# A change to a kernel

A Trainium2 kernel in raw Bass for eight cores. Each change is traced through the code before it is run; then its result is given, and at the end why.

## The inputs

From the reference program:

~~~python
kernel_name = 'mk_prb_d2_jaxref_r8_879a21'
~~~

The reference program's inputs, by name, type and shape, before any split over the cores:

~~~text
L0_attn_inputs: float32 [4, 512, 512]
L0_attn_conv_w: float32 [3, 512, 384]
L0_attn_conv_b: float32 [384]
L0_attn_wq: float32 [128, 16, 64]
L0_attn_bq: float32 [16, 64]
L0_attn_wk: float32 [128, 16, 64]
L0_attn_bk: float32 [16, 64]
L0_attn_wv: float32 [128, 16, 64]
L0_attn_bv: float32 [16, 64]
L0_attn_wo: float32 [16, 64, 128]
L0_attn_bo: float32 [128]
L0_attn_proj_w: float32 [128, 512]
L0_attn_proj_b: float32 [512]
L0_ffn_W_base: float32 [512, 512]
L0_ffn_b_base: float32 [512]
L0_ffn_W_router: float32 [8, 512]
L0_ffn_A_stack: float32 [8, 16, 512]
L0_ffn_B_stack: float32 [8, 512, 16]
L1_attn_wq: float32 [512, 512]
L1_attn_bq: float32 [512]
L1_attn_wk: float32 [512, 512]
L1_attn_bk: float32 [512]
L1_attn_wv: float32 [512, 512]
L1_attn_bv: float32 [512]
L1_attn_wl: float32 [512, 512]
L1_attn_bl: float32 [512]
L1_ffn_qweight_gu: uint32 [64, 2752]
L1_ffn_qzeros_gu: uint32 [4, 344]
L1_ffn_scales_gu: float32 [4, 2752]
L1_ffn_g_idx_gu: int32 [512]
L1_ffn_qweight_down: uint32 [172, 512]
L1_ffn_qzeros_down: uint32 [10, 64]
L1_ffn_scales_down: float32 [10, 512]
L1_ffn_g_idx_down: int32 [1376]
~~~

## The kernel

This version passes the check below. Parts that the changes do not touch are left out, as marked.

~~~python
import math
from contextlib import ExitStack
import concourse.bass as bass
from concourse import mybir
F32 = mybir.dt.float32
BF16 = mybir.dt.bfloat16
U32 = mybir.dt.uint32
U16 = mybir.dt.uint16
U8 = mybir.dt.uint8
I32 = mybir.dt.int32
ALU = mybir.AluOpType
ACT = mybir.ActivationFunctionType
AX_X = mybir.AxisListType.X
P = 128
CORES = 8
BATCH, SEQ, D = 4, 512, 512
L = BATCH * SEQ // CORES
HALVES = SEQ // L
NT = L // P
KD = D // P
EPS = 1e-5
TAPS = 3
# ... lines 23 to 26 left out
HG = 4
# ... lines 28 to 30 left out
ORDER = tuple((hg, b) for first in range(0, NHG - 2) for hg, b in ((first, 0), (first, 1))) + tuple((hg, b) for b in range(NBLK) for hg in range(NHG - 2, NHG))
# ... lines 32 to 50 left out
H1, DH1 = 32, 16
N_W1 = 3 * KD * D
STAGE = 92 * 1024
KEYS_AT = 32768 + 4096 + 4096 + 16384
QPARTS = (0, 0, 0, 1, 1, 2)
KPARTS = (0, 1, 2, 0, 1, 0)
KS = len(QPARTS) * DH1
HPT = P // DH1
NQ = D // P
NQK = 2 * NQ
TPG = 4
NG = P // TPG
NCH = NT
HB = NG // 2
OB = 4
OA = NG // OB
INTER = 1376
FT = -(-INTER // P)
NPACK = 8
G_GU, G_D = D // P, INTER // P
GU_COLS = 2 * FT * P
GU_ROW = GU_COLS + GU_COLS // NPACK
D_ROW = D + D // NPACK
N_INDEX = KD + FT
C_SHIFT, C_LOW, C_ONES, C_GROUP, C_WRAPPED, N_CONTROL = N_INDEX, N_INDEX + 1, N_INDEX + 2, N_INDEX + 3, N_INDEX + 4, N_INDEX + 5
B_CONV, B_Q, B_K, B_V, B_O, B_Q1, B_K1 = 0, 3, 11, 19, 27, 28, 32
N_BF = 36
def spread(ap, n):
    return ap.unsqueeze(2).broadcast_to([ap.shape[0], ap.shape[1], n])
def by_place(ap):
    return ap.rearrange("p (c q g) -> p c q g", q=TPG, g=NG)
def by_token(ap):
    return ap.rearrange("p (c g q) -> p c q g", q=TPG, g=NG)
def carrier_of(nc, ctx, name):
    s = ctx.enter_context(nc.semaphore(name))
    return lambda eng: eng.sem_inc(s, 1)
SIZE = {F32: 4, BF16: 2, U32: 4, I32: 4}
SBUF_FIRST = 16512
class Sbuf:
    def __init__(self, nc):
        self.nc, self.next = nc, SBUF_FIRST
    def __call__(self, name, shape, dt, offset):
        return self.nc.alloc_sbuf_tensor_at(name, shape, dt, offset=offset)
    def bytes_of(self, shape, dt):
        return -(-math.prod(shape[1:]) * SIZE[dt] // 32) * 32
    def small(self, name, shape, dt=F32):
        t = self(name, shape, dt, self.next)
        self.next += self.bytes_of(shape, dt)
        return t
    def room(self, size):
        first = self.next
        self.next += size
        return first
    def row(self, offset, shapes):
        made = []
        for name, shape, dt in shapes:
            made.append(self(name, shape, dt, offset))
            offset += self.bytes_of(shape, dt)
        return made
def layer0(nc, ctx, at, ps, x, w_conv_in, w_rest_in, bias_f, proj_b, base_b, ident, ident_bf, causal, iota8,
           w1_in, gu_packed_in, gu_table, gu_zeros, index_rows, d_packed_in, d_table, index_in, keep):
    x1, idf, w_conv, xin, w1, gu, idx, w1_loaded, w, dpk, sh, bf = (keep[n] for n in "x1 idf w_conv xin w1 gu idx w1_loaded w_rest dpk sh bf".split())
    def sem(name):
        return ctx.enter_context(nc.semaphore(name))
    sb = at.small
    pk, zt = at.row(at.stage + KEYS_AT, (("pk", [P, KD, GU_COLS // 4], U32), ("zt", [P, 2, GU_COLS // 4], U32)))
    xT, conv, kh, prob, probT, qh, vh, a, har, hT, brow = at.row(at.stage, (
        ("xT", [P, KD, LC], F32), ("conv", [P, 3, L], F32), ("kh", [P, NPAIR, 2, L], F32), ("prob", [P, 3, HG * P], F32),
        ("probT", [P, 2, HG * P], F32), ("qh", [P, NPAIR, L], F32), ("vh", [P, NBLK, H0 * DH0], F32), ("a", [P, L], F32),
        ("har", [P, NT, AR], F32), ("hT", [P, L], F32), ("brow", [P, D], F32)))
    o, brow2, neg = at.row(at.stage + KEYS_AT + 6 * GU_COLS, (("o", [P, NPAIR, L], F32), ("brow2", [P, D], F32), ("neg", [P, HG * P], BF16)))
    tab, = at.row(at.stage + 4 * (KD * LC + 3 * L + 2 * NPAIR * L), (("tab", [P, GU_COLS // 2], F32),))
    ir, near, same, chosen = at.row(at.stage + 4 * (KD * LC + 3 * L + 2 * NPAIR * L + 3 * HG * P + 2 * HG * P + NPAIR * L), (
        ("ir", [P, P], I32), ("near", [P, P], F32), ("same", [P, P], F32), ("chosen", [P, P], F32)))
    idb = sb("idb", [P, P], BF16)
    io8 = sb("io8", [P, NT * NE])
# ... lines 127 to 130 left out
    sums = sb("sums", [P, 3, HG])
# ... lines 132 to 137 left out
    rmx = sb("rmx", [P, NT])
    rp = sb("rp", [P, NT, NE])
    rs = sb("rs", [P, NT])
    top = sb("top", [P, NT, 8])
    topi = sb("topi", [P, NT, 8], U32)
    topf = sb("topf", [P, NT, 8])
    wsel = sb("wsel", [P, NT, 2])
    eq = sb("eq", [P, 2, NT, NE])
    comb = sb("comb", [P, NT, NE])
    MM, SC, PT, AV, BASE = 0, 2, 4, 5, 6
    CONV = (MM, MM + 1, BASE)
    XT = SC
# ... lines 150 to 158 left out
    index_chain, index_ready, gu_nib, gu_z_turned, gu_z_split, gu_sum = (
        sem(n) for n in "index_chain index_ready gu_nib gu_z_turned gu_z_split gu_sum".split())
# ... lines 161 to 177 left out
    SELECTED = 2
    GROUPS = ((0, 512), (512, 1024), (1024, GU_COLS // 2))
    CHOICE = ((XT, XT + 1, XT + 2, XT + 3), (MM, MM + 1, BASE, BASE + 1), (XT, XT + 1, XT + 2, XT + 3))
# ... lines 181 to 188 left out
    gi, shift_gu, low, ones = sh[:, 0:N_INDEX], *(sh[:, n:n + 1].bitcast(U32) for n in (C_SHIFT, C_LOW, C_ONES))
# ... lines 190 to 192 left out
    def gu_turned(dve, k):
        z = gu[:, k, GU_COLS:GU_ROW].bitcast(U32)
        dve.wait_ge(gu_in[k], 16)
        dve.tensor_scalar(z, z, ones, None, ALU.bitwise_xor).then_inc(gu_z_turned, 1)
    def gu_split(dve, k):
        zv = gu[:, k, GU_COLS:GU_ROW].bitcast(U32).rearrange("p (b n) -> p b n", b=2 * FT)
# ... lines 199 to 204 left out
    def gu_summed(dve, k):
# ... lines 206 to 208 left out
        dve.tensor_tensor(v, v, zt[:, k % 2, :].bitcast(U16), ALU.add).then_inc(gu_sum, 1)
    def gu_scaled(dve, k, half):
        c = slice(half * GU_COLS // 2, (half + 1) * GU_COLS // 2)
# ... lines 212 to 215 left out
        dve.scalar_tensor_tensor(v, pk[:, k, :].bitcast(U8)[:, c], 16.0, v, ALU.subtract, ALU.mult).then_inc(gu_made, 1)
    keep["gu_steps"] = (gu_nibbles, gu_turned, gu_split, gu_summed, gu_scaled)
    def mm_bank(use, hg=0):
        n = {"q": 3 * hg + (hg > 0), "k": 3 * hg + 1 + (hg > 0), "v": 3 * hg + 2 + (hg > 0), "ar": 3, "hT": 3 * NHG + 1, "wo": 3 * NHG + 2}[use]
        return MM + n % 2
    def tile_rows(t):
        return min(P, LC - t * P)
    def on_sync(sp):
# ... lines 224 to 229 left out
        sp.dma_start(idf[:], ident).then_inc(ident_in, 16)
        sp.dma_start(w_conv[:, 0:CONV_LOAD], w_conv_in[:, 0:CONV_LOAD]).then_inc(conv_in[0], 16)
        for n in range(1, N_CONV_LOADS):
            c = slice(n * CONV_LOAD, (n + 1) * CONV_LOAD)
            sp.dma_start(w_conv[:, c], w_conv_in[:, c]).then_inc(conv_in[n], 16)
            packed(n - 1)
        sp.dma_start(bf[:], bias_f).then_inc(const_in, 16)
# ... lines 237 to 239 left out
        def rest(n):
            c = slice(*REST_LOADS[n])
# ... lines 242 to 250 left out
        for n in range(3):
            c = slice(n * KD * D, (n + 1) * KD * D)
            sp.dma_start(w1[:, c], w1_in[:, c]).then_inc(w1_loaded[n], 16)
# ... lines 254 to 257 left out
    def on_pool(pool):
# ... lines 259 to 263 left out
        def gather(k):
            first, table = (GU_COLS, gu_zeros) if k < SELECTED else (0, gu_table)
            pool.indirect_dma_start(gu[:, k, first:GU_ROW], None, table, bass.IndirectOffsetOnAxis(idx[:, k:k + 1], 0)).then_inc(gu_in[k], 16)
# ... lines 267 to 272 left out
        for n, c in enumerate((slice(0, 1), slice(1, NTC))):
# ... lines 274 to 281 left out
        for s in range(STEPS):
            pool.wait_ge(rsum_ready, s + 1)
            pv = prob[:, s % 3, :].rearrange("p (h k) -> p h k", h=HG)
            pool.tensor_tensor(pv, pv, spread(rsum[:, s % 3, :], P), ALU.mult).then_inc(prob_ready, 1)
            if s == S_RESIDUAL:
                pool.wait_ge(brow_in, 32)
                pool.tensor_tensor(brow[:], brow[:], brow2[:], ALU.add).then_inc(brow_ready, 1)
                pool.wait_ge(brow_ready, 1)
                pool.wait_ge(res_in, 16)
            if S_RESIDUAL <= s < S_RESIDUAL + NT:
                t = s - S_RESIDUAL
                pool.tensor_tensor(x1[:, t, :], x1[:, t, :], brow[:], ALU.add).then_inc(res_ready, 1)
# ... lines 294 to 307 left out
    def on_act(act):
        def spread_out(n):
            first, end = GROUPS[n]
            for r in range(KD):
                c = r % 2 * GU_COLS // 2
                act.wait_ge(group_full, KD * n + r + 1)
                act.activation(gu[:, r // 2, c + first:c + end], ps[:, CHOICE[n][r], 0:end - first], ACT.Copy).then_inc(group_out, 1)
        def bias(col, r=slice(0, P)):
            return bf[r, col:col + 1]
        def queries(hg):
            act.wait_ge(q_full, hg + 1)
            for hp in range(2):
                act.activation(qh[:, 2 * hg + hp, :], ps[:, mm_bank("q", hg), hp * L:(hp + 1) * L], ACT.Identity,
                               bias=bias(B_Q + 2 * hg + hp)).then_inc(q_ready, 1)
        def even_keys(hg):
            act.wait_ge(k_full, hg + 1)
            r = slice(0, DH0)
            for hp in range(2):
                act.activation(kh[r, 2 * hg + hp, 0, :], ps[r, mm_bank("k", hg), hp * L:(hp + 1) * L], ACT.Identity,
                               bias=bias(B_K + 2 * hg + hp, r)).then_inc(k_even_ready, 1)
        def exps(s):
# ... lines 329 to 331 left out
            for h in range(HG):
                e = act.activation(prob[:, s % 3, h * P:(h + 1) * P], ps[:, SC + s % 2, h * P:(h + 1) * P], ACT.Exp,
                                   bias=nmx[:, s % 3, h:h + 1], scale=DH0 ** -0.5, accum_out=sums[:, s % 3, h:h + 1])
            e.then_inc(exp_done, 1)
        def outputs(s):
            hg, b = ORDER[s]
            act.wait_ge(av_done, s + 1)
            c = slice(0, L) if s < PAIRED else slice(b * P, (b + 1) * P)
            for hp in range(2):
                act.activation(o[:, 2 * hg + hp, c], ps[:, AV, hp * L + c.start:hp * L + c.stop], ACT.Identity,
                               bias=bias(B_V + 2 * hg + hp)).then_inc(o_ready, 1)
# ... lines 343 to 347 left out
        def projected(t):
            act.wait_ge(wo_done, t + 1)
            act.activation(a[:, t * P:(t + 1) * P], ps[:, mm_bank("wo"), t * P:(t + 1) * P], ACT.Identity, bias=bias(B_O)).then_inc(a_ready, 1)
        for k in range(0, KD, 2):
            act.wait_ge(xt_done, k + 1)
            act.activation(xT[:, k, :], ps[:, XT + k, 0:LC], ACT.Copy).then_inc(xT_act, 1)
        spread_out(2)
        act.wait_ge(const_in, 16 * N_CONST)
        for m in range(3):
            act.wait_ge(conv_full, m + 1)
            act.activation(conv[:, m, :], ps[:, CONV[m], 0:L], ACT.Identity, bias=bias(B_CONV + m)).then_inc(conv_ready, 1)
# ... lines 359 to 362 left out
        act.activation(har[:], ps[:, mm_bank("ar"), 0:NT * AR].rearrange("p (t n) -> p t n", t=NT), ACT.Copy).then_inc(har_ready, 1)
        queries(1)
        even_keys(1)
        for s in range(STEPS + 3):
# ... lines 367 to 374 left out
            if s == S_ADAPTERS:
                act.wait_ge(hT_full, 1)
                act.activation(hT[:], ps[:, mm_bank("hT"), 0:L], ACT.Copy).then_inc(hT_ready, 1)
# ... lines 378 to 384 left out
    def on_dve(dve):
        def norm():
# ... lines 387 to 393 left out
            def guarded(first, end, n):
                dve.wait_ge(mv_done, end)
                dve.tensor_scalar(veps[:, first:end], mv[:, first:end, 1], EPS, None, ALU.add).then_inc(ve_ready, 1)
# ... lines 397 to 405 left out
            for t in range(NTC):
                v = xin[0:tile_rows(t), t, :]
                dve.wait_ge(rstd_ready, min(t, 1) + 1)
                dve.tensor_scalar(v, v, mv[0:tile_rows(t), t, 0:1], rstd[0:tile_rows(t), t:t + 1], ALU.subtract, ALU.mult).then_inc(xn_ready, 1)
        def choose():
# ... lines 411 to 419 left out
            dve.scalar_tensor_tensor(chosen[:], near[:], wrapped, same[:], ALU.is_equal, ALU.add).then_inc(choice_chain, 1)
# ... lines 421 to 435 left out
        def odd_keys(hg):
            dve.wait_ge(k_full, hg + 1)
            r = slice(DH0, P)
            for hp in range(2):
                dve.tensor_scalar(kh[r, 2 * hg + hp, 1, :], ps[r, mm_bank("k", hg), hp * L:(hp + 1) * L],
                                  bf[r, B_K + 2 * hg + hp:B_K + 2 * hg + hp + 1], None, ALU.add).then_inc(k_odd_ready, 1)
# ... lines 442 to 471 left out
        def router_combine():
# ... lines 473 to 476 left out
            for j in range(2):
                e = dve.tensor_tensor(eq[:, j, :, :], eq[:, j, :, :], spread(wsel[:, :, j], NE), ALU.mult)
            chain(12, e)
            chain(R_STEPS, dve.tensor_tensor(comb[:], eq[:, 0, :, :], eq[:, 1, :, :], ALU.add))
        def router_weigh():
            for t in range(NT):
                hv = har[:, t, 0:ER].rearrange("p (e r) -> p e r", e=NE)
                dve.scalar_tensor_tensor(hv, hv, LORA_SCALE, spread(comb[:, t, :], RANK), ALU.mult, ALU.mult).then_inc(comb_ready, 1)
        ROUTER = (router_shift, router_probs, router_top, router_share, router_combine, router_weigh)
        def maxes(s):
            dve.wait_ge(sc_full, s + 1)
            dve.tensor_reduce(mx[:, s % 3, :], ps[:, SC + s % 2, :].rearrange("p (h k) -> p h k", h=HG), AX_X, ALU.max).then_inc(mx_ready, 1)
# ... lines 489 to 491 left out
            dve.tensor_scalar(nmx[:, s % 3, :], mx[:, s % 3, :], -DH0 ** -0.5, None, ALU.mult).then_inc(nmx_ready, 1)
        def recips(s):
# ... lines 494 to 496 left out
            dve.reciprocal(rsum[:, s % 3, :], sums[:, s % 3, :]).then_inc(rsum_ready, 1)
# ... lines 498 to 502 left out
        def tile_sum(t):
            dve.wait_ge(base_full, t + 1)
            dve.wait_ge(res_ready, NT)
            dve.tensor_tensor(x1[:, t, :], ps[:, BASE + t, :], x1[:, t, :], ALU.add).then_inc(x1_ready, 1)
            dve.wait_ge(x1_ready, t + 1)
            dve.bn_stats(keep["stats1"][:, t, :], x1[:, t, :]).then_inc(st1_done, 1)
        def tile_moments(t):
# ... lines 510 to 513 left out
            dve.tensor_scalar(keep["veps1"][:, t:t + 1], keep["mv1"][:, t, 1:2], EPS, None, ALU.add).then_inc(keep["ve1_ready"], 1)
# ... lines 515 to 518 left out
        for k in range(1, KD, 2):
            dve.wait_ge(xt_done, k + 1)
            dve.tensor_copy(xT[:, k, :], ps[:, XT + k, 0:LC]).then_inc(xT_dve, 1)
# ... lines 522 to 538 left out
        for s in range(STEPS + 3):
# ... lines 540 to 553 left out
            if s in S_ROUTER:
                ROUTER[S_ROUTER.index(s)]()
    def on_pe(pe):
        def transposes_in():
            for t in range(NTC):
                pe.wait_ge(xn_ready, t + 1)
                for k in range(KD):
                    r = tile_rows(t)
                    last = pe.transpose(ps[:, XT + k, t * P:t * P + r], xin[0:r, t, k * P:(k + 1) * P], idf[0:r, 0:r])
                    if t == NTC - 1:
                        last.then_inc(xt_done, 1)
        def scales_chosen(n):
            first, end = GROUPS[n]
            for r in range(KD):
                own = slice(P // KD * r, P // KD * r + G_GU)
                pe.matmul(ps[:, CHOICE[n][r], 0:end - first], chosen[own, :], tab[own, first:end], start=True, stop=True).then_inc(group_full, 1)
        def convolution():
            for j in range(TAPS):
                for k in range(KD):
# ... lines 573 to 580 left out
                    first, end = j + k == 0, j == TAPS - 1 and k == KD - 1
                    for m in range(3):
                        last = pe.matmul(ps[:, CONV[m], 0:L], w_conv[:, c + m * W:c + (m + 1) * W], xT[:, k, j:j + L], start=first, stop=end)
# ... lines 584 to 624 left out
        def tokens(t):
            return slice(1 + t * P, 1 + (t + 1) * P)
        def project_ar():
# ... lines 628 to 630 left out
            for t in range(NT):
                for k in range(KD):
                    last = pe.matmul(ps[:, mm_bank("ar"), t * AR:(t + 1) * AR], xT[:, k, tokens(t)], w[:, R_AR + k * AR:R_AR + (k + 1) * AR],
                                     start=(k == 0), stop=(k == KD - 1))
            last.then_inc(ar_full, 1)
        def base(t):
            pe.wait_ge(rest_in[4], 16)
            for k in range(KD):
                last = pe.matmul(ps[:, BASE + t, :], xT[:, k, tokens(t)], w[:, R_BASE + k * D:R_BASE + (k + 1) * D], start=(k == 0), stop=False, skip_group_check=True)
            if t == NT - 1:
                last.then_inc(base_read, 1)
        def scores(s):
# ... lines 643 to 649 left out
            bank = ps[:, SC + s % 2, :]
            pe.matmul(bank, idb[:], neg[:], start=True, stop=False, skip_group_check=True)
            for hp in range(2):
                last = pe.matmul(bank[:, hp * 2 * P:(hp + 1) * 2 * P], qh[:, 2 * hg + hp, b * P:(b + 1) * P],
                                 kh[:, 2 * hg + hp, :, b * P:(b + 1) * P], start=False, stop=(hp == 1), skip_group_check=True)
            last.then_inc(sc_full, 1)
        def transposes(s):
# ... lines 657 to 659 left out
            for h in range(HG):
                last = pe.transpose(ps[:, PT, h * P:(h + 1) * P], prob[:, s % 3, h * P:(h + 1) * P], idf[:])
            last.then_inc(tr_full, 1)
        def weighted(s):
# ... lines 664 to 671 left out
            for h in range(HG):
                r, c = DH0 * (h % 2), h // 2 * L + b * P
                last = pe.matmul(ps[r:r + DH0, AV, c:c + P], vh[:, b, (hg * HG + h) * DH0:(hg * HG + h + 1) * DH0],
                                 probT[:, s % 2, h * P:(h + 1) * P], start=True, stop=True, skip_group_check=True)
            last.then_inc(av_done, 1)
        def out_proj(hg, c, evacuated):
# ... lines 678 to 681 left out
            for hp in range(2):
                n = 2 * hg + hp
                last = pe.matmul(ps[:, mm_bank("wo"), c], w[:, R_WO + n * W:R_WO + (n + 1) * W], o[:, n, c], start=(n == 0), stop=(n == NPAIR - 1), skip_group_check=True)
            if hg == NHG - 1:
                last.then_inc(wo_done, 1)
        def added(t):
            pe.wait_ge(a_ready, t + 1)
            pe.matmul(ps[:, BASE + t, :], a[:, t * P:(t + 1) * P], w[:, R_PROJ:R_PROJ + D], start=False, stop=True, skip_group_check=True).then_inc(base_full, 1)
        def adapters(t):
            pe.wait_ge(hT_ready, 1)
            pe.wait_ge(rest_in[6], 16)
            pe.matmul(ps[:, BASE + t, :], hT[:, t * P:(t + 1) * P], w[:, R_B:R_B + D], start=False, stop=False, skip_group_check=True)
        def adapters_turned():
            pe.wait_ge(comb_ready, NT)
            pe.wait_ge(k_even_ready, 2 * NHG)
            pe.wait_ge(k_odd_ready, 2 * NHG)
            for t in range(NT):
                last = pe.transpose(ps[:, mm_bank("hT"), t * P:(t + 1) * P], har[:, t, 0:ER], idf[:])
# ... lines 700 to 716 left out
        for s in range(STEPS + 3):
# ... lines 718 to 724 left out
            if s in S_BASE:
                base(S_BASE.index(s))
            if s == S_ADAPTERS:
                adapters_turned()
                out_proj(0, slice(0, L), NBLK)
            if s == STEPS:
                out_proj(1, slice(0, L), PAIRED)
            if s == STEPS + 1:
                for t in range(NT):
                    adapters(t)
                out_proj(NHG - 2, slice(0, P), PAIRED + 2)
                out_proj(NHG - 1, slice(0, P), PAIRED + 4)
# ... lines 737 to 739 left out
            if s == STEPS + 2:
                out_proj(NHG - 2, slice(P, L), PAIRED + 6)
            if 3 <= s:
                weighted(s - 3)
        out_proj(NHG - 1, slice(P, L), PAIRED + 8)
        added(1)
    return on_sync, on_pool, on_act, on_dve, on_pe
def layer1(nc, ctx, at, ps, bias_f, bv1, d_table, qk_dram, out, keep):
    x1, idf, w1, gu, d, idx, mv, w1_loaded, dpk, sh, bf = (keep[n] for n in "x1 idf w1 gu d idx mv1 w1_loaded dpk sh bf".split())
    def sem(name):
        return ctx.enter_context(nc.semaphore(name))
    sb = at.small
    NH = 4
    third = 4 * KD * D
# ... lines 754 to 765 stand in the diff
    mx, sm, rs = at.row(at.stage + 32768 + 4096, (("mx1", [P, NCH, NG], F32), ("sm1", [P, NCH, NG], F32), ("rs1", [P, NCH, NG], F32)))
# ... lines 767 to 791 stand in the diff
    def placed(c, k):
        return xT[:, k:k + 2, c * P:(c + 1) * P].rearrange("p k (q g) -> p k q g", q=TPG)
    def turned_in(c, k):
        return ps[:, XT[c][k // 2], 0:2 * P].rearrange("p (k g q) -> p k q g", k=2, g=NG)
    def on_sync(sp):
        sp.dma_start(bvb[:], bass.AP(bv1.tensor, 0, [[0, P], [1, D]])).then_inc(const_in, 16)
        for u in range(NQK):
            sp.wait_ge(s_["lo_ready"], u + 1)
            sp.dma_start(qk_dram[u // NQ, u % NQ].rearrange("w p t -> p w t"), qk3[:, u, :, :]).then_inc(qk_out[u // NQ], 16)
            if u % NQ == NQ - 1:
                n, dst, parts = ((0, qb, QPARTS), (1, kb, KPARTS))[u // NQ]
                sp.wait_ge(qk_out[n], 16 * NQ)
                for place, part in enumerate(parts):
                    src = bass.AP(qk_dram.tensor, (n * NQ * 3 + part) * P * L, [[HPT * L, DH1], [3 * P * L, NQ], [1, HPT * L]])
                    own = dst[place:KS:len(parts), :, :].rearrange("p (u h) t -> p u (h t)", h=HPT)
                    sp.dma_start(own, src).then_inc(qk_in, 16)
        for t in range(NT):
            sp.wait_ge(s_["y_done"], t + 1)
            sp.dma_start(out[t * P:(t + 1) * P, :], x1[:, t, :]).then_inc(out_out, 16)
        sp.wait_ge(out_out, 16 * NT)
    def on_pool(pool):
        def gather(n):
            pool.indirect_dma_start(d[:, n, :], None, d_table, bass.IndirectOffsetOnAxis(idx[:, KD + n:KD + n + 1], 0)).then_inc(d_in, 16)
# ... lines 815 to 908 stand in the diff
            dve.wait_ge(keep["rstd_ready1"], t + 1)
            dve.tensor_scalar(xn[:, t, :].rearrange("p (b r) -> p b r", b=NPACK), x1[:, t, :].rearrange("p (r b) -> p b r", b=NPACK),
                              mv[:, t, 0:1], rstd[:, t:t + 1], ALU.subtract, ALU.mult).then_inc(s_["xn_ready1"], 1)
        def rest(u):
            dve.wait_ge(s_["hi_ready"], u + 1)
            if u >= 2:
                dve.wait_ge(s_["lo_ready"], u - 1)
            dve.scalar_tensor_tensor(rf[:, u % 2, :], ps[:, QK[u // 2], u % 2 * L:(u % 2 + 1) * L], bf[:, B_Q1 + u:B_Q1 + u + 1], qk3[:, u, 0, :], ALU.add, ALU.subtract).then_inc(s_["r_ready"], 1)
        def value_rows(c):
            dve.wait_ge(const_in, 16)
            dve.wait_ge(s_["v_full1"], c + 1)
            dve.wait_ge(s_["qk_full"], NQ // 2)
# ... lines 921 to 933 stand in the diff
                g = slice(hf * HB, (hf + 1) * HB)
                v = ps[:, SC + hf, :].rearrange("p (g t) -> p g t", t=H1)
                dve.tensor_reduce(mx[:, c, g], v, AX_X, ALU.max).then_inc(s_["mx_ready1"], 1)
            for hf in range(2):
                g = slice(hf * HB, (hf + 1) * HB)
                v = ps[:, SC + hf, :].rearrange("p (g t) -> p g t", t=H1)
                dve.wait_ge(s_["mx_ready1"], 2 * c + 2)
                dve.tensor_tensor(S[:, c, g, :], v, spread(mx[:, c, g], H1), ALU.subtract).then_inc(s_["sub_ready"], 1)
        def sums(c):
            dve.wait_ge(s_["exp_ready"], c + 1)
            dve.tensor_reduce(sm[:, c, :], S[:, c, :, :], AX_X, ALU.add).then_inc(s_["sum_ready"], 1)
            dve.wait_ge(s_["sum_ready"], c + 1)
            dve.reciprocal(rs[:, c, :], sm[:, c, :]).then_inc(s_["rs_ready"], 1)
# ... lines 947 to 966 stand in the diff
            dve.tensor_scalar(v, v, shift, low, ALU.logical_shift_right, ALU.bitwise_and).then_inc(s_["d_nib"], 1)
        def d_prepared():
            dve.wait_ge(d_in, 16 * FT)
            z, half = d[:, :, D:D_ROW].bitcast(U32), D // NPACK
            dve.tensor_scalar(z, z, ones, None, ALU.bitwise_xor).then_inc(s_["d_z_turned"], 1)
            dve.wait_ge(s_["d_z_turned"], 1)
            dve.wait_ge(s_["lo_ready"], NQK)
            dve.tensor_scalar(dzt[:, :, 0:half], z, low, None, ALU.bitwise_and).then_inc(s_["d_z_split"], 1)
        def d_summed():
            z, half = d[:, :, D:D_ROW].bitcast(U32), D // NPACK
# ... lines 977 to 979 left out
            v = dpk[:].rearrange("p n c -> p (n c)").bitcast(U16)
            dve.tensor_tensor(v, v, dzt[:].rearrange("p n c -> p (n c)").bitcast(U16), ALU.add).then_inc(s_["d_sum"], 1)
        def d_scaled(n):
            dve.wait_ge(s_["d_sum"], 1)
            v = d[:, n, 0:D]
            dve.scalar_tensor_tensor(v, dpk[:, n, :].bitcast(U8), 16.0, v, ALU.subtract, ALU.mult).then_inc(s_["d_made"], 1)
        def gated(m):
            b = m % 2
            dve.wait_ge(s_["th_done"], m + 1)
            dve.scalar_tensor_tensor(gs[:, b, :], th[:, b, :], 1.0, ps[:, MM + b, 0:L], ALU.add, ALU.mult).then_inc(s_["gs_done"], 1)
            dve.wait_ge(s_["gs_done"], m + 1)
            if m >= NH:
                dve.wait_ge(s_["down_done"], m - NH + 1)
            dve.tensor_tensor(by_token(h[:, m % NH, :]), by_place(gs[:, b, :]), by_place(ps[:, MM + b, L:2 * L]), ALU.mult).then_inc(s_["h_ready"], 1)
        tile_sum, tile_moments = keep["tile_steps"]
        norm(0)
        tile_sum(1)
        tile_moments(1)
        norm(1)
        nibbles, turned, split, summed, scaled = keep["gu_steps"]
        for k in LATE:
            nibbles(dve, k)
            turned(dve, k)
            split(dve, k)
            summed(dve, k)
# ... lines 1005 to 1012 stand in the diff
                value_rows(0)
        value_rows(1)
        gated(0)
# ... lines 1016 to 1023 stand in the diff
                gated(m)
            for f, c in before.get(m, ()):
                f(c)
            if 2 < m + 1 < FT:
                d_scaled(m + 1)
            for f, c in after.get(m, ()):
                f(c)
        for t in range(NT):
            dve.wait_ge(s_["down_done"], FT + t)
            dve.wait_ge(s_["x1c_ready"], NCH)
            v = x1[:, t, :].rearrange("p (i b) -> p b i", b=2)
            dve.scalar_tensor_tensor(v, ps[:, ACC + t, :].rearrange("p (b i) -> p b i", b=2), 0.5, v, ALU.mult, ALU.add).then_inc(s_["y_done"], 1)
    def on_pe(pe):
        def transposes_in(c):
            pe.wait_ge(s_["xn_ready1"], c + 1)
            for k in range(KD):
                last = pe.transpose(ps[:, XT[c][k // 2], k % 2 * P:(k % 2 + 1) * P], xn[:, c, k * P:(k + 1) * P], idf[:])
# ... lines 1041 to 1049 stand in the diff
            for k in range(KD):
                if u == 0:
                    input_ready(t, k)
                c = (u // NQ * KD + k) * D + u % NQ * P
                first = u % 2 * L + t * P
                last = pe.matmul(ps[:, QK[u // 2], first:first + P], w1[:, c:c + P], xT[:, k, t * P:(t + 1) * P], start=(k == 0), stop=(k == KD - 1), skip_group_check=True)
            if t == NCH - 1 and u % 2:
                last.then_inc(s_["qk_full"], 1)
        def project_v(c):
            pe.wait_ge(w1_loaded[2], 16)
            for k in range(KD):
                n = (2 * KD + k) * D
                last = pe.matmul(ps[:, V[c], :], xT[:, k, c * P:(c + 1) * P], w1[:, n:n + D], start=(k == 0), stop=(k == KD - 1))
            last.then_inc(s_["v_full1"], 1)
        def scores(c):
            pe.wait_ge(qk_in, 16 * (len(QPARTS) + len(KPARTS)))
            if c > 0:
                pe.wait_ge(s_["sub_ready"], 2 * c)
            for g in range(NG):
                for q in range(TPG):
                    t = c * P + NG * q + g
                    col = (g % HB) * H1
                    last = pe.matmul(ps[32 * q:32 * q + 32, SC + g // HB, col:col + H1], qb[:, :, t], kb[:, :, t],
# ... lines 1073 to 1102 stand in the diff
            if m < 2:
                pe.wait_ge(s_["y_ready"], 1)
                if m == 1:
                    pe.wait_ge(s_["r_ready"], 2)
            else:
                pe.wait_ge(s_["h_ready"], m - 1)
            for up in range(2):
                for k in range(KD):
                    last = pe.matmul(ps[:, MM + m % 2, up * L:(up + 1) * L], gu_tile(m, k, up), xT[:, k, :], start=(k == 0), stop=(k == KD - 1))
            last.then_inc(s_["gu_full"], 1)
        def down(n):
            if n == 0:
                pe.wait_ge(s_["r_ready"], NQK)
            pe.wait_ge(s_["h_ready"], n + 1)
            pe.wait_ge(s_["d_made"], n + 1)
            for t in range(NT):
                last = pe.matmul(ps[:, ACC + t, :], h[:, n % NH, t * P:(t + 1) * P], d[:, n, 0:D], start=(n == 0), stop=(n == FT - 1), skip_group_check=True)
                if t == NT - 1 or n == FT - 1:
                    last.then_inc(s_["down_done"], 1)
        for c in range(NCH):
            transposes_in(c)
            for u in range(NQK):
                project_qk(u, c)
# ... lines 1126 to 1133 stand in the diff
                weighted(M_WEIGHTED.index(m))
            if m >= LAG:
                down(m - LAG)
        for n in range(FT - LAG, FT):
            down(n)
    return on_sync, on_pool, on_act, on_dve, on_pe
def block_kernel(nc, x, w_conv_in, w_rest_in, bias_f, proj_b, base_b, w1_in, bv1, gu_packed_in, gu_table, gu_zeros, index_rows, d_packed_in, d_table, index_in,
                 ident, ident_bf, causal, iota8, out):
    qk_dram = nc.dram_tensor("qk_dram", [2, NQ, 3, P, L], BF16, kind="Internal").ap()
    with ExitStack() as ctx:
        at = Sbuf(nc)
        keep = {"x1": at.small("x1", [P, NT, D]), "idf": at.small("idf", [P, P]), "gu": at.small("gu", [P, KD, GU_ROW]),
                "idx": at.small("idx", [P, N_INDEX], U32), "sh": at.small("sh", [P, N_CONTROL], I32),
                "stats1": at.small("stats1", [P, NT, 6]), "mv1": at.small("mv1", [P, NT, 2]), "veps1": at.small("veps1", [P, NT]), "rstd1": at.small("rstd1", [P, NT]), "dpk": at.small("dpk", [P, FT, D // 4], U32), "bf": at.small("bf", [P, N_BF])}
        at.w1 = at.room(4 * N_W1)
        keep["w_conv"], keep["xin"] = at.row(at.w1, (("w_conv", [P, N_CONV], F32), ("xin", [P, NTC, D], F32)))
        keep["w1"] = at("w1", [P, N_W1], F32, at.w1)
        at.rest = at.room(max(4 * N_REST, 4 * FT * (D_ROW + D // 4)))
        keep["w_rest"], keep["d"] = at("w_rest", [P, N_REST], F32, at.rest), at("d", [P, FT, D_ROW], F32, at.rest)
        at.stage = at.room(STAGE)
        keep["d_in"] = ctx.enter_context(nc.semaphore("d_in"))
        keep["w1_loaded"] = [ctx.enter_context(nc.semaphore(f"w1_loaded{n}")) for n in range(3)]
        for n in ("gu_made", "dpk_in", "base_full", "st1_done", "ve1_ready", "rstd_ready1"):
            keep[n] = ctx.enter_context(nc.semaphore(n))
        ps = ctx.enter_context(nc.psum_tensor("ps", [P, 8, 512], F32))
        first_layer = layer0(nc, ctx, at, ps, x, w_conv_in, w_rest_in, bias_f, proj_b, base_b, ident, ident_bf, causal, iota8,
                             w1_in, gu_packed_in, gu_table, gu_zeros, index_rows, d_packed_in, d_table, index_in, keep)
        second_layer = layer1(nc, ctx, at, ps, bias_f, bv1, d_table, qk_dram, out, keep)
# ... lines 1162 to 1198 left out
def kernel(**inputs):
# ... lines 1200 to 1204 left out
    w_rest = np.concatenate([
        a["L0_attn_wq"].reshape(W, H0 * DH0), a["L0_attn_wk"].reshape(W, H0 * DH0), a["L0_attn_wv"].reshape(W, H0 * DH0),
        tiles(np.concatenate([a["L0_ffn_A_stack"].reshape(ER, D).T, a["L0_ffn_W_router"].T], 1)), tiles(a["L0_ffn_W_base"].T),
        tiles(a["L0_attn_wo"].reshape(H0 * DH0, W)), a["L0_attn_proj_w"],
        a["L0_ffn_B_stack"].transpose(0, 2, 1).reshape(ER, D)], 1)
    by_d = lambda w: np.ascontiguousarray(w.reshape(-1, HPT, DH1, *w.shape[1:]).swapaxes(1, 2)).reshape(w.shape)
    bias_f = np.concatenate([a[n].reshape(-1, P).T for n in (
        "L0_attn_conv_b", "L0_attn_bq", "L0_attn_bk", "L0_attn_bv", "L0_attn_bo")]
        + [by_d(a[n]).reshape(-1, P).T for n in ("L1_attn_bq", "L1_attn_bk")], 1)
    by_nibble = np.arange(D).reshape(D // NPACK, NPACK).T.reshape(-1)
    wv1 = a["L1_attn_wv"].reshape(H1, DH1, D).transpose(1, 0, 2).reshape(D, D)
    bv1 = a["L1_attn_bv"].reshape(H1, DH1).T.reshape(D)
    w1 = np.concatenate([tiles(w.T[by_nibble]) for w in (by_d(a["L1_attn_wq"]), by_d(a["L1_attn_wk"]), wv1)], 1)
# ... lines 1218 to 1221 left out
    index = np.concatenate([a["L1_ffn_g_idx_gu"][by_nibble], padded(a["L1_ffn_g_idx_down"], 0)[rows]]).reshape(-1, P).T
    index = np.concatenate([index, control], 1).astype(np.int32)
# ... lines 1224 to 1233 left out
    shared = {
        "w_conv_in": tiles(a["L0_attn_conv_w"].reshape(TAPS * D, 3 * W)), "w_rest_in": w_rest, "bias_f": bias_f,
        "proj_b": a["L0_attn_proj_b"], "base_b": a["L0_ffn_b_base"], "w1_in": w1, "bv1": bv1,
        "gu_packed_in": words(np.concatenate([gu_bytes, gu_bytes], 0).reshape(P, -1)), "gu_table": gu_table, "gu_zeros": gu_zeros, "index_rows": index_rows,
        "d_packed_in": words(d_bytes.reshape(P, -1)), "d_table": d_table, "index_in": index,
        "ident": np.eye(P, dtype=np.float32), "ident_bf": np.eye(P).astype(ml_dtypes.bfloat16),
        "causal": np.tile(above, (1, HG)), "iota8": np.tile(np.arange(NE, dtype=np.float32), (P, NT)),
# ... lines 1241 to 1250 left out
~~~

## The check

Each version is built for the chip and then run in the instruction-level simulator with its race detector on. The run must end, and the outputs must be finite and agree with the reference within bounds. A version can fail by a data race, a semaphore race, a deadlock, NaN or inf, wrong values, a read of memory that it has not written, or a refusal by the build. The simulator fills memory that was never written with NaN and refuses most reads of bytes that still belong to an earlier tile.

## Change 1, to the kernel above

~~~diff
--- before.py
+++ after.py
@@ -754,12 +754,10 @@
     yf, vT = at.row(at.w1, (("yf", [P, NCH, D], F32), ("vT", [P, NCH, D], F32)))
     S, = at.row(at.w1 + third, (("S", [P, NCH, NG, H1], F32),))
     th, gs, h = at.row(at.w1 + 2 * third, (("th", [P, 2, L], F32), ("gs", [P, 2, L], F32), ("h", [P, NH, L], F32)))
-    vb, xT, xn, qb, kb, vp3, qk3 = at.row(at.stage, (
-        ("vb", [P, NCH, NG, 2, TPG, 2, DH1], BF16), ("xT1", [P, KD, L], F32), ("xn1", [P, NT, D], F32),
-        ("qb", [KS, H1, L], BF16), ("kb", [KS, H1, L], BF16), ("vp3", [P, NCH, NG, 3, DH1], BF16), ("qk3", [P, NQK, 3, L], BF16)))
-    pp, osb = at.row(at.stage + KEYS_AT - 16384, (("pp", [P, NCH, 3, NG * H1], BF16), ("osb", [P, OA, OB, H1], F32)))
-    T, cx, ct = at.row(at.stage + KEYS_AT + 16384 + 6144, (
-        ("T", [P, NCH, NG * H1], F32), ("cx", [P, OA * TPG, DH1], F32), ("ct", [P, NCH // 2, DH1, H1], F32)))
+    T, ct = at.row(at.stage, (("T", [P, NCH, NG * H1], F32), ("ct", [P, NCH, DH1, H1], F32)))
+    xT, xn, qb, kb, qk3 = at.row(at.stage + 32768, (
+        ("xT1", [P, KD, L], F32), ("xn1", [P, NT, D], F32),
+        ("qb", [KS, H1, L], BF16), ("kb", [KS, H1, L], BF16), ("qk3", [P, NQK, 3, L], BF16)))
     dzt = at("dzt", [P, FT, D // 4], U32, at.rest + 4 * FT * D_ROW)
     rf = at("rf", [P, 2, L], F32, at.rest + 4 * FT * D_ROW)
     bvb = at("bvb", [P, D], F32, at.stage + STAGE - 4 * D)
@@ -767,25 +765,22 @@
     veps = keep["veps1"]
     rstd = keep["rstd1"]
     MM, ACC, SC, OUT = 0, 2, 4, 6
-    TR = SC
     XT, QK, V = ((OUT, SC), (SC + 1, OUT)), (MM + 1, ACC, ACC + 1, SC), (MM, OUT + 1)
     carry = carrier_of(nc, ctx, "carrier1")
     const_in, qk_in, out_out = sem("const1_in"), sem("qk_in"), sem("out_out")
     qk_out = [sem("q_out"), sem("k_out")]
     d_in = keep["d_in"]
-    names = ("zeroed1 xn_ready1 xt_done1 xT_act1 xT_dve1 "
+    names = ("xn_ready1 xt_done1 xT_act1 "
              "qk_full v_full1 hi_ready r_ready mid_ready lo_ready y_ready sc_full1 mx_ready1 sub_ready exp_ready "
-             "vT_ready vh_ready vr_ready vm_ready vl_ready v_hm_placed v_l_placed sum_ready rs_ready p_ready T_ready ph_ready T_rest pm_ready pl_ready "
-             "av_done1 o_ready1 otr_full cx_ready ct_ready x1c_ready gu_full th_done gs_done h_ready down_done y_done "
+             "vT_ready sum_ready rs_ready p_ready T_ready "
+             "av_done1 ct_ready x1c_ready gu_full th_done gs_done h_ready down_done y_done "
              "d_nib d_z_turned d_z_split d_sum d_made")
     s_ = {n: sem(n) for n in names.split()}
-    def v_view(c):
-        return vT[:, c, :].rearrange("p (d g) -> p g d", g=NG)
     def gu_tile(m, k, up):
         c = (2 * m + up) * P
         return gu[:, k, c:c + P]
     shift, low, ones = (sh[:, n:n + 1].bitcast(U32) for n in (C_SHIFT, C_LOW, C_ONES))
-    M_SCORES, M_WEIGHTED, M_TURNED = (3, 4), (7, 8), (8, 9)
+    M_SCORES, M_WEIGHTED = (4, 5), (7, 8)
     LATE = (KD - 1,)
     LAG = 3
     D_SECOND = 4 * R_WO // (4 * D_ROW)
@@ -815,94 +810,49 @@
         def last_qk(u):
             pool.wait_ge(s_["mid_ready"], u + 1)
             pool.tensor_tensor(qk3[:, u, 2, :], rf[:, u % 2, :], qk3[:, u, 1, :], ALU.subtract).then_inc(s_["lo_ready"], 1)
-        def v_rest(c):
-            pool.wait_ge(s_["vh_ready"], c + 1)
-            pool.tensor_tensor(v_view(c), v_view(c), vp3[:, c, :, 0, :], ALU.subtract).then_inc(s_["vr_ready"], 1)
-        def v_last(c):
-            pool.wait_ge(s_["vm_ready"], c + 1)
-            pool.tensor_tensor(vp3[:, c, :, 2, :], v_view(c), vp3[:, c, :, 1, :], ALU.subtract).then_inc(s_["vl_ready"], 1)
         def normalise(c):
             pool.wait_ge(s_["rs_ready"], c + 1)
             pool.tensor_tensor(S[:, c, :, :], S[:, c, :, :], spread(rs[:, c, :], H1), ALU.mult).then_inc(s_["p_ready"], 1)
-        def last_part(c):
-            pool.wait_ge(s_["pm_ready"], c + 1)
-            pool.tensor_tensor(pp[:, c, 2, :], T[:, c, :], pp[:, c, 1, :], ALU.subtract).then_inc(s_["pl_ready"], 1)
         def context(c):
             pool.wait_ge(s_["ct_ready"], c + 1)
             v = x1[:, c, :].rearrange("p (h d) -> p h d", d=DH1)
-            pool.tensor_tensor(v, v, ct[:, 0, :, :].rearrange("p d h -> p h d"), ALU.add).then_inc(s_["x1c_ready"], 1)
+            pool.tensor_tensor(v, v, ct[:, c, :, :].rearrange("p d h -> p h d"), ALU.add).then_inc(s_["x1c_ready"], 1)
         pool.wait_ge(keep["base_full"], NT)
         for n in range(D_SECOND, FT):
             gather(n)
         for u in range(NQK):
-            g = slice(u % NQ * (NG // NQ), (u % NQ + 1) * (NG // NQ))
-            pool.memset(vb[:, u // NQ, g].rearrange("p g n q w d -> p (g n q w d)").bitcast(U32), 0).then_inc(s_["zeroed1"], 1)
-        for u in range(NQK):
             last_qk(u)
-        for c in range(NCH):
-            v_rest(c)
-        for c in range(NCH):
-            v_last(c)
-        for f, c in ((normalise, 0), (normalise, 1), (last_part, 0), (last_part, 1), (context, 0), (context, 1)):
+        for f, c in ((normalise, 0), (normalise, 1), (context, 0), (context, 1)):
             f(c)
     def on_act(act):
-        def qk_parts(u):
+        def qk_high(u):
             act.wait_ge(s_["qk_full"], u // 2 + 1)
             act.activation(qk3[:, u, 0, :], ps[:, QK[u // 2], u % 2 * L:(u % 2 + 1) * L], ACT.Identity, bias=bf[:, B_Q1 + u:B_Q1 + u + 1]).then_inc(s_["hi_ready"], 1)
+        def qk_mid(u):
             act.wait_ge(s_["r_ready"], u + 1)
             act.activation(qk3[:, u, 1, :], rf[:, u % 2, :], ACT.Copy).then_inc(s_["mid_ready"], 1)
-        def v_first(c):
-            act.wait_ge(s_["vT_ready"], c + 1)
-            act.activation(vp3[:, c, :, 0, :], v_view(c), ACT.Copy).then_inc(s_["vh_ready"], 1)
-        def v_mid(c):
-            act.wait_ge(s_["vr_ready"], c + 1)
-            act.activation(vp3[:, c, :, 1, :], v_view(c), ACT.Copy).then_inc(s_["vm_ready"], 1)
-        def place_l(c):
-            act.wait_ge(s_["vl_ready"], c + 1)
-            act.wait_ge(s_["zeroed1"], NQK)
-            for q in range(TPG):
-                r = slice(32 * q, 32 * q + 32)
-                last = act.activation(vb[r, c, :, 1, q, 0, :], vp3[r, c, :, 2, :], ACT.Copy)
-            last.then_inc(s_["v_l_placed"], 1)
         def exps(c):
             act.wait_ge(s_["sub_ready"], 2 * c + 2)
             v = S[:, c, :, :].rearrange("p g t -> p (g t)")
             act.activation(v, v, ACT.Exp, scale=DH1 ** -0.5).then_inc(s_["exp_ready"], 1)
-        def prob_hi(c):
-            act.wait_ge(s_["T_ready"], c + 1)
-            act.wait_ge(s_["sc_full1"], NCH)
-            act.activation(pp[:, c, 0, :], T[:, c, :], ACT.Copy).then_inc(s_["ph_ready"], 1)
-        def prob_mid(c):
-            act.wait_ge(s_["T_rest"], c + 1)
-            act.activation(pp[:, c, 1, :], T[:, c, :], ACT.Copy).then_inc(s_["pm_ready"], 1)
-        def o_copy(c):
-            act.wait_ge(s_["av_done1"], c + 1)
-            if c > 0:
-                act.wait_ge(s_["otr_full"], c)
-            for hf in range(2):
-                act.activation(osb[:, :, 2 * hf:2 * hf + 2, :].rearrange("p a b h -> p b a h"),
-                               ps[:, OUT + hf, :].rearrange("p (b a h) -> p b a h", b=2, h=H1), ACT.Copy).then_inc(s_["o_ready1"], 1)
         def gate_tanh(m):
             act.wait_ge(s_["gu_full"], m + 1)
             if m >= 2:
                 act.wait_ge(s_["gs_done"], m - 1)
             act.activation(th[:, m % 2, :], ps[:, MM + m % 2, 0:L], ACT.Tanh, scale=0.5).then_inc(s_["th_done"], 1)
-        for c, k in ((0, 0), (0, 2), (1, 0)):
+        for c, k in ((0, 0), (0, 2), (1, 0), (1, 2)):
             act.wait_ge(s_["xt_done1"], 2 * c + k // 2 + 1)
             act.activation(placed(c, k), turned_in(c, k), ACT.Copy).then_inc(s_["xT_act1"], 1)
+        qk_high(0)
         for u in range(NQK):
-            qk_parts(u)
-        v_first(0)
-        gate_tanh(0)
-        v_first(1)
-        v_mid(0)
-        gate_tanh(1)
-        v_mid(1)
-        at = {2: ((place_l, 0),), 3: ((place_l, 1), (exps, 0)), 4: ((exps, 1),), 5: ((prob_hi, 0), (prob_mid, 0)), 6: ((prob_hi, 1), (prob_mid, 1)), 7: ((o_copy, 0),), 8: ((o_copy, 1),)}
+            if u + 1 < NQK:
+                qk_high(u + 1)
+            qk_mid(u)
+        at = {M_SCORES[0]: (exps, 0), M_SCORES[1]: (exps, 1)}
         for m in range(FT):
-            if m > 1:
-                gate_tanh(m)
-            for f, c in at.get(m, ()):
+            gate_tanh(m)
+            if m in at:
+                f, c = at[m]
                 f(c)
     def on_dve(dve):
         def norm(t):
@@ -921,13 +871,6 @@
             dve.tensor_tensor(yf[:, c, :], ps[:, V[c], :], bvb[:], ALU.add).then_inc(s_["y_ready"], 1)
             dve.wait_ge(s_["y_ready"], c + 1)
             dve.transpose(vT[:, c, :], yf[:, c, :]).then_inc(s_["vT_ready"], 1)
-        def place_hm(c):
-            dve.wait_ge(s_["vm_ready"], c + 1)
-            dve.wait_ge(s_["zeroed1"], NQK)
-            for q in range(TPG):
-                r = slice(32 * q, 32 * q + 32)
-                last = dve.tensor_copy(vb[r, c, :, 0, q, :, :], vp3[r, c, :, 0:2, :])
-            last.then_inc(s_["v_hm_placed"], 1)
         def max_sub(c):
             dve.wait_ge(s_["sc_full1"], c + 1)
             for hf in range(2):
@@ -947,20 +890,9 @@
         def turn(c):
             dve.wait_ge(s_["p_ready"], c + 1)
             dve.transpose(T[:, c, :], S[:, c, :, :].rearrange("p g t -> p (g t)")).then_inc(s_["T_ready"], 1)
-        def prob_rest(c):
-            dve.wait_ge(s_["ph_ready"], c + 1)
-            dve.tensor_tensor(T[:, c, :], T[:, c, :], pp[:, c, 0, :], ALU.subtract).then_inc(s_["T_rest"], 1)
         def fold(c):
-            dve.wait_ge(s_["otr_full"], c + 1)
-            if c > 0:
-                dve.wait_ge(s_["ct_ready"], c)
-            for hf in range(2):
-                v = ps[:, TR + hf, :].rearrange("p (n w d) -> p n d w", w=2, d=DH1)
-                dve.tensor_reduce(cx[:, hf * HB:(hf + 1) * HB, :], v, AX_X, ALU.add).then_inc(s_["cx_ready"], 1)
-            dve.wait_ge(s_["cx_ready"], 2 * c + 2)
-            if c > 0:
-                dve.wait_ge(s_["x1c_ready"], c)
-            dve.transpose(ct[:, 0, :, :].rearrange("p d h -> p (d h)"), cx[:].rearrange("p n d -> p d n")).then_inc(s_["ct_ready"], 1)
+            dve.wait_ge(s_["av_done1"], c + 1)
+            dve.transpose(ct[:, c, :, :].rearrange("p d h -> p (d h)"), ps[:, OUT + c, :]).then_inc(s_["ct_ready"], 1)
         def d_nibbles():
             dve.wait_ge(keep["dpk_in"], 16)
             v = dpk[:].rearrange("p n c -> p (n c)")
@@ -1005,8 +937,6 @@
             for half in range(2):
                 scaled(dve, k, half)
         d_nibbles()
-        dve.wait_ge(s_["xt_done1"], 2 * NCH)
-        dve.tensor_copy(placed(1, 2), turned_in(1, 2)).then_inc(s_["xT_dve1"], 1)
         for u in range(NQK):
             rest(u)
             if u == 1:
@@ -1016,8 +946,9 @@
         d_prepared()
         gated(1)
         d_summed()
-        d_scaled(0)
-        before = {2: ((place_hm, 0), (d_scaled, 1), (d_scaled, 2)), 3: ((max_sub, 0),), 4: ((sums, 0), (max_sub, 1), (place_hm, 1)), 5: ((turn, 0), (sums, 1), (prob_rest, 0)), 6: ((turn, 1), (prob_rest, 1))}
+        for n in range(3):
+            d_scaled(n)
+        before = {4: ((max_sub, 0),), 5: ((sums, 0), (max_sub, 1)), 6: ((turn, 0), (sums, 1)), 7: ((turn, 1),)}
         after = {8: ((fold, 0),), 9: ((fold, 1),)}
         for m in range(FT):
             if m > 1:
@@ -1041,9 +972,7 @@
                 if k % 2:
                     last.then_inc(s_["xt_done1"], 1)
         def input_ready(c, k):
-            pe.wait_ge(s_["xT_act1"], (k // 2 + 1, KD // 2 + 1)[c])
-            if c == 1 and k >= 2:
-                pe.wait_ge(s_["xT_dve1"], 1)
+            pe.wait_ge(s_["xT_act1"], c * (KD // 2) + k // 2 + 1)
         def project_qk(u, t):
             if t == 0 and u % NQ == 0:
                 pe.wait_ge(w1_loaded[u // NQ], 16)
@@ -1073,30 +1002,14 @@
                                      start=True, stop=True, skip_group_check=True)
             last.then_inc(s_["sc_full1"], 1)
         def weighted(c):
-            pe.wait_ge(s_["pl_ready"], c + 1)
-            pe.wait_ge(s_["v_hm_placed"], c + 1)
-            pe.wait_ge(s_["v_l_placed"], c + 1)
-            if c > 0:
-                pe.wait_ge(s_["o_ready1"], 2 * c)
-            if c == 0:
-                pe.wait_ge(s_["y_ready"], NCH)
+            pe.wait_ge(s_["T_ready"], c + 1)
+            pe.wait_ge(s_["vT_ready"], NCH)
             for g in range(NG):
-                out_g = ps[:, OUT + g // HB, (g % HB) * H1:(g % HB + 1) * H1]
-                p3 = [pp[:, c, n, g * H1:(g + 1) * H1] for n in range(3)]
-                v_hm, v_l0 = (vb[:, c, g, n, :, :, :].rearrange("p q w d -> p (q w d)") for n in range(2))
-                for n in range(3):
-                    pe.matmul(out_g, v_hm, p3[n], start=(n == 0), stop=False, skip_group_check=True)
-                last = pe.matmul(out_g, v_l0, p3[0], start=False, stop=True, skip_group_check=True)
+                for q in range(TPG):
+                    own = slice(32 * q, 32 * q + 32)
+                    last = pe.matmul(ps[own, OUT + c, :].rearrange("p (d g) -> p g d", g=NG)[:, g, :], T[own, c, g * H1:(g + 1) * H1],
+                                     vT[own, c, :].rearrange("p (d g) -> p g d", g=NG)[:, g, :], start=True, stop=True, skip_group_check=True)
             last.then_inc(s_["av_done1"], 1)
-        def transposes_out(c):
-            pe.wait_ge(s_["o_ready1"], 2 * c + 2)
-            if c == 0:
-                pe.wait_ge(s_["sub_ready"], 2 * NCH)
-            else:
-                pe.wait_ge(s_["cx_ready"], 2 * c)
-            for n in range(OA):
-                last = pe.transpose(ps[:, TR + n // 4, (n % 4) * P:(n % 4 + 1) * P], osb[:, n, :, :].rearrange("p b h -> p (b h)"), idf[:])
-            last.then_inc(s_["otr_full"], 1)
         def gate_up(m):
             if m == 0:
                 pe.wait_ge(keep["gu_made"], 2 * KD)
@@ -1126,8 +1039,6 @@
             project_v(c)
         for m in range(FT):
             gate_up(m)
-            if m in M_TURNED:
-                transposes_out(M_TURNED.index(m))
             if m in M_SCORES:
                 scores(M_SCORES.index(m))
             if m in M_WEIGHTED:
~~~

### Trace

1. The diff, hunk by hunk.
 - Layout: `vb`, `vp3`, `pp`, `osb` and `cx` go. `T` and a two-chunk `ct` sit at `at.stage`. `xT, xn, qb, kb, qk3` form one row at `at.stage + 32768`.
 - Names: the semaphores of the split V and split probability paths go, with `xT_dve1`, `TR`, `v_view` and `M_TURNED`. `M_SCORES` becomes (4, 5).
 - Pool: the memsets, `v_rest`, `v_last` and `last_part` go. `context` reads `ct[:, c]`.
 - ACT: `qk_parts` splits into `qk_high` and `qk_mid`, with the next high issued before the current mid. ACT also takes the turn-in copy (1, 2). V parts, probability parts and `o_copy` go.
 - DVE: `place_hm`, `prob_rest` and the `placed(1, 2)` copy go. `fold` transposes straight from PSUM bank `OUT + c`. The schedule shifts.
 - PE: `input_ready` counts `xT_act1` only. `weighted` does 32-row fp32 matmuls on `T` and `vT`. `transposes_out` goes.

2. Offsets within the stage. L = 256, NT = NCH = 2, KD = 4, NG = 32, NQK = 8. `T` is 2·1024·4 = 8192 bytes at 0. `ct` is 2·16·32·4 = 4096 bytes, ending at 12288. `xT` starts at 32768, `xn` at 36864, `qb` at 40960, `kb` at 57344. `qk3` is 8·3·256·2 = 12288 bytes at 73728, ending at 86016. `bvb` begins at 94208 − 2048 = 92160. Within layer 1's row nothing overlaps. `qk3` previously followed `vp3` (6144 bytes) and so began at 79872; it has moved down by 6144.

3. What else lives at the new `qk3`? Layer 0 places `pk` and `zt` at `at.stage + KEYS_AT`, with KEYS_AT = 57344. FT = 11, so GU_COLS = 2816. `pk` takes 4·704·4 = 11264 bytes, ending at 68608. `zt` is 2·704·4 = 5632 bytes, 68608 to 74240. Its slot 1 covers 71424 to 74240. `qk3[:, 0, 0, :]` is 512 bytes, 73728 to 74240, exactly the tail of that slot.

4. Is `zt` slot 1 still live in layer 1? `LATE = (KD - 1,)` gives k = 3, and layer 1's DVE runs `summed(dve, k)`. That executes `dve.tensor_tensor(v, v, zt[:, k % 2, :].bitcast(U16), ALU.add)`, reading all of slot 1. So it is live until that instruction completes. DVE runs it after `norm(1)`.

5. Does anything order ACT's first write behind it? `qk_high(0)` waits only `act.wait_ge(s_["qk_full"], 1)`. That increment comes from PE at t = 1, u = 1. PE's project needs `xT_act1` counts up to 4 and `w1_loaded`. `xT_act1` comes from ACT after `xt_done1`, which follows `xn_ready1`, whose second increment is `norm(1)`. DVE issues `norm(1)` before the late nibbles, turn, split and sum. So the chain leaves DVE before the `zt` read, and nothing returns to it. The w1 load's own waits stand in left-out lines; no printed line makes it follow layer 1's late sum.

6. What ordered it earlier? The removed DVE `tensor_copy(placed(1, 2), ...)` stood after `d_nibbles()`, and PE waited `xT_dve1` for c = 1, k ≥ 2. That made `qk_full` follow `summed(3)`. The new `input_ready` waits `c * (KD // 2) + k // 2 + 1`, at most 4, all from ACT. The edge is gone just as `qk3` moves onto `zt`. ACT's write of `qk3[:, 0, 0, :]` and DVE's read of `zt[:, 1]` are unordered: a race on 512 bytes per partition.

7. Other `qk3` writes. `qk3[:, 1, 0]` starts at 75264 and `qk3[:, 0, 1]` at 74240, both beyond `zt`. `kb` covers `pk`, but its DMA follows `lo_ready`, hence `rest(u)`, which DVE issues after `scaled`; a DVE chain stands between. Only unit 0's high part collides.

8. The new ACT order. `qk_high(0)`, then for u = 0 `qk_high(1)`, then `qk_mid(0)`. `qk_high(1)` reads `ps[:, QK[0], 256:512]`, bank 1. DVE `rest(0)` waits `hi_ready` ≥ 1 and reads `ps[:, QK[0], 0:256]`, also bank 1. Is one held for the other? `qk_high(1)` waits `qk_full` ≥ 1, already met; `rest(0)` is released by `qk_high(0)`. Neither waits on the other. The Trainium skill's PSUM page says two engines on one bank and quadrant collide, reads against reads and disjoint columns included. Formerly `qk_parts(0)` waited `r_ready` ≥ 1 before high 1 was issued. The same holds for u = 2, 4, 6. For odd u, high u + 1 is in the next bank.

9. The shared `rf`. `rest(u)` with u ≥ 2 waits `lo_ready` ≥ u − 1, and `lo_ready` follows `mid_ready`, so slot u % 2 is free. The three-stage chain makes progress: hi(u + 1) never waits on anything from unit u.

10. Weighted layout. `T[32q + t, g·32 + i]` comes from 32×32 blocks of `S`; `vT[32q + h, d·32 + g]` from `yf`. The matmul gives row 32q + i, column d·32 + g, and `fold` turns it into `ct[32q + g, d·32 + i]`. The token 32q + g matches `t = c * P + NG * q + g`. Each matmul has K = 32, M = 32, N = 16, with row group and column group both q, so different row tiles write different quadrants. No group accumulates, so clearing written bits loses nothing.

11. Bank reuse and progress. Bank 7 was V[1], read before `vT_ready` reaches 2, which `weighted` awaits. `fold(0)` reads bank 6 while `weighted(1)` writes bank 7. At m = 4 PE runs `scores(0)`, DVE `max_sub(0)`, ACT `exps(0)`; at m = 5 `scores(1)` waits `sub_ready` ≥ 2. `turn(0)` at DVE m = 6 precedes `weighted(0)` at PE m = 7, whose `gate_up(7)` needs only `h_ready` ≥ 6. `turn(1)` at DVE m = 7 serves `weighted(1)` at m = 8. No cycle appears.

12. Weighing. The arithmetic and the slot counts hold and no operand looks illegal. Unordered pairs remain, among them ACT's `qk3[:, 0, 0, :]` write against DVE's `zt` slot 1 read, and ACT's `qk_high(u + 1)` read against DVE's `rest(u)` read in one PSUM bank. The first is met earliest in program order and is a write against a read in SBUF, missing its edge on every schedule. A data race is the forecast.

Verdict before the run: it fails with a data race (chance of passing: 4 in 100).

### Result

The version failed with a data race.

~~~text
RaceCondition: Single-core race (core 0)
WRITE(qk3_120) without proper synchronization with prior op READ(zt_66) which is DVE instruction #124, but this WRITE is only synchronized with DVE instructions through #119.
Prior Instruction I-800 : DVE TensorTensor wait:S[gu_z_split]>=8 out=[dt.uint16@pk_65_set+4224:[[5632, 128], [1, 1408]]] in=[dt.uint16@pk_65_set+4224:[[5632, 128], [1, 1408]], dt.uint16@zt_66_set+1408:[[2816, 128], [1, 1408]]] op=AluOpType.add  update:S[gu_sum]++1
Current Instruction I-461 : ACT Activation wait:S[qk_full]>=1 out=[dt.bfloat16@qk3_120_set:[[6144, 128], [1, 256]]] in=[dt.float32@ps_set+512:[[4096, 128], [1, 256]], dt.float32@bf_59_set+28:[[36, 128], [1, 1]], 1, 0] func=ActivationFunctionType.Identity  update:S[hi_ready]++1
~~~

## Trying a fix

Steps 3 to 6 found this fault: WRITE(qk3_120) is I-461, `qk_high(0)` behind `qk_full` >= 1, and READ(zt_66) is I-800, the slot 1 add of `summed(dve, 3)`, DVE #124 against the #119 reached. Placing `qk3` at its former offset 79872 avoids the overlap without delaying ACT. Step 8's shared-bank reads need one more edge, on `rest`.

~~~diff
--- before.py
+++ after.py
@@ -756,7 +756,8 @@
     th, gs, h = at.row(at.w1 + 2 * third, (("th", [P, 2, L], F32), ("gs", [P, 2, L], F32), ("h", [P, NH, L], F32)))
     T, ct = at.row(at.stage, (("T", [P, NCH, NG * H1], F32), ("ct", [P, NCH, DH1, H1], F32)))
-    xT, xn, qb, kb, qk3 = at.row(at.stage + 32768, (
+    xT, xn, qb, kb = at.row(at.stage + 32768, (
         ("xT1", [P, KD, L], F32), ("xn1", [P, NT, D], F32),
-        ("qb", [KS, H1, L], BF16), ("kb", [KS, H1, L], BF16), ("qk3", [P, NQK, 3, L], BF16)))
+        ("qb", [KS, H1, L], BF16), ("kb", [KS, H1, L], BF16)))
+    qk3, = at.row(at.stage + STAGE - 4 * D - 6 * NQK * L, (("qk3", [P, NQK, 3, L], BF16),))
     dzt = at("dzt", [P, FT, D // 4], U32, at.rest + 4 * FT * D_ROW)
     rf = at("rf", [P, 2, L], F32, at.rest + 4 * FT * D_ROW)
@@ -861,5 +862,5 @@
                               mv[:, t, 0:1], rstd[:, t:t + 1], ALU.subtract, ALU.mult).then_inc(s_["xn_ready1"], 1)
         def rest(u):
-            dve.wait_ge(s_["hi_ready"], u + 1)
+            dve.wait_ge(s_["hi_ready"], u + 2 - u % 2)
             if u >= 2:
                 dve.wait_ge(s_["lo_ready"], u - 1)
~~~

`qk3` now covers 79872 to 92160: clear of `zt`, which ends at 74240, and ending where `bvb` begins. For even u, `rest(u)` waits for both high parts of its bank. ACT issues `qk_high(u + 1)` before `qk_mid(u)`, so this closes no cycle, and the count peaks at 8 = NQK. What remains is a further race that the first hid, perhaps against a layer 0 buffer whose ordering ran through the removed `xT_dve1` wait. Chance of passing: 84 in 100.

The patched version gave wrong values.

~~~text
output 0 (4, 512, 512): relative error 3.873e-01 (under 2e-2 is asked for); farthest at (1, 239, 415): 0.9597206115722656 for -13.320579528808594
~~~

### A second try, on top of the first

The first fault is gone: the run reaches its outputs, and wrong values that the race hid now show. `turned_in` splits columns as (g q) and `placed` stores (q g), so `xT` column 32q + g holds token 4g + q. `yf`, the scores and T keep that place order. The new `weighted` and `fold` leave it in `ct` rows, and `context` adds row 32q + g to `x1` row 32q + g, another token. Step 10 takes place for token. The removed `o_copy`, `transposes_out` and old `fold` led to row 32B + 4a + q with g = 8B + a, which is 4g + q; dropping them set this off. Either the order is restored after attention, or never changed. Keeping `xT` in token order retains the direct `fold`; `gated`, the other user of the order, must then write `h` straight.

~~~diff
--- before.py
+++ after.py
@@ -789,5 +789,5 @@
         return xT[:, k:k + 2, c * P:(c + 1) * P].rearrange("p k (q g) -> p k q g", q=TPG)
     def turned_in(c, k):
-        return ps[:, XT[c][k // 2], 0:2 * P].rearrange("p (k g q) -> p k q g", k=2, g=NG)
+        return ps[:, XT[c][k // 2], 0:2 * P].rearrange("p (k q g) -> p k q g", k=2, g=NG)
     def on_sync(sp):
         sp.dma_start(bvb[:], bass.AP(bv1.tensor, 0, [[0, P], [1, D]])).then_inc(const_in, 16)
@@ -924,5 +924,5 @@
             if m >= NH:
                 dve.wait_ge(s_["down_done"], m - NH + 1)
-            dve.tensor_tensor(by_token(h[:, m % NH, :]), by_place(gs[:, b, :]), by_place(ps[:, MM + b, L:2 * L]), ALU.mult).then_inc(s_["h_ready"], 1)
+            dve.tensor_tensor(h[:, m % NH, :], gs[:, b, :], ps[:, MM + b, L:2 * L], ALU.mult).then_inc(s_["h_ready"], 1)
         tile_sum, tile_moments = keep["tile_steps"]
         norm(0)
~~~

With both patterns (q g), `xT` column 32q + g is token 32q + g, so `ct` rows match `x1` rows. Attention runs over the heads of one token and is indifferent to token order, and `down` still gets `h` by token. No wait, count or offset moves, and the run already ended without a race report. The risk is a smaller value error beside this one, such as an axis order in the new matmul operands, though these agree when recounted. Chance of passing: 93 in 100.

The patched version passed the check.

The last run confirms that both patches together give the right values with no race reported; the patched version was not run on a chip. The token-order edits cure the second fault and keep the direct `fold`. `rest`'s stricter wait gives up the overlap of `rest(u)` with `qk_high(u + 1)` for even u; no run tested that edit alone. In the printed lines `by_place` and `by_token` now have no caller and could go.

## Why change 1 failed

Two engines' accesses to the same bytes of SBUF, at least one of them a write, need an order between them, by a semaphore or a chain of semaphores: the Trainium skill's overview page calls the engines independent and unsynchronised access a real hazard. Before the change, both the separate bytes and the `xT_dve1` wait protected these lines. The repair restores only the separate bytes, which suffices here. A chip would be exposed to harm from the failing version, if ACT arrives first (not run).

The second fault's rule is that a permutation applied on the way in must be undone before the result meets data in the original order. The old output path undid it for attention, and `by_token` undid it for `h`. The change took out the first of the two while `placed` stayed. A softmax over heads hides such a slip, since each token's result is right by itself; it shows only at the residual addition.

The trace in hindsight. The forecast was right about the first run. Steps 3 to 6 decided it: the 512-byte overlap, the late read of slot 1, and the lost `xT_dve1` edge.

Step 2's account of the old offset, 79872, and of the shift by 6144 holds.

Step 10 says "The token 32q + g matches `t = c * P + NG * q + g`". That t is a column of `xT`, a place, and within its chunk it holds token 4g + q. So step 12's "The arithmetic and the slot counts hold" is false for the arithmetic, and the race hid a second fault. Step 5 rested partly on left-out lines for the w1 load.

Step 8's same-bank reads were not reported. The patched version orders them, so whether the checker would have flagged them stays open.

To carry over. When a buffer is moved while a cross-engine copy and its wait are deleted, list in bytes what late instructions still read or write at the new place, and check either that the bytes are separate or that a remaining semaphore chain orders the new accesses after those. When an output path is shortened, follow one token's row from the input to the residual addition.
